# A change to a kernel

A Trainium2 kernel in Tile for eight cores. Each change is traced through the code before it is run; then its result is given, and at the end why.

## The inputs

From the reference program:

~~~python
kernel_name = 'mk_prb_d1_jaxref_r4_cb0548'
~~~

The reference program's inputs, by name, type and shape, before any split over the cores:

~~~text
L0_attn_hidden_states: bfloat16 [2, 4096, 256]
L0_attn_W_in: bfloat16 [256, 1288]
L0_attn_conv_w: bfloat16 [768, 4]
L0_attn_conv_b: bfloat16 [768]
L0_attn_dt_bias: bfloat16 [8]
L0_attn_A_log: bfloat16 [8]
L0_attn_D: bfloat16 [8]
L0_attn_rms_w: bfloat16 [512]
L0_attn_W_out: bfloat16 [512, 256]
L0_attn_ln_g: bfloat16 [256]
L0_attn_ln_b: bfloat16 [256]
L0_ffn_weight: bfloat16 [256, 256]
L0_ffn_aux_weight1: bfloat16 [256, 256]
L0_ffn_aux_weight2: bfloat16 [256, 256]
L0_ffn_bias: bfloat16 [256]
~~~

## The kernel

This version passes the check below.

~~~python
import numpy as np
import concourse.bass as bass
from concourse import mybir
from concourse.replica_groups import get_cc_xor_peer_info
F32 = mybir.dt.float32
BF16 = mybir.dt.bfloat16
ACT = mybir.ActivationFunctionType
ALU = mybir.AluOpType
ET = mybir.EngineType
PSUM = bass.MemoryType.PSUM
P = 128
NC = 8
T = P * NC
DM = 256
NH = 8
EPS = 1e-5
def input_shard_spec():
    return {}
def bc(ap, axis, n):
    return ap.unsqueeze(axis).to_broadcast(
        list(ap.shape[:axis]) + [n] + list(ap.shape[axis:])
    )
def heads(ap):
    return ap.rearrange("p (t q two) -> p t q two", t=4, two=2)
def per_head(ap):
    return ap.rearrange("p (t two) -> p t two", two=2).unsqueeze(2).to_broadcast([ap.shape[0], 4, 64, 2])
def kernel(tc, ins, outs):
    nc = tc.nc
    out = outs[0]
    pfx = "L0_attn_"
    hs = ins[pfx + "hidden_states"][:, :, :].rearrange("b t d -> (b t) d")
    w_in = ins[pfx + "W_in"]
    mask_tab = nc.inline_tensor(
        np.array([0, 1, 1, 1, 0, 1, 1, 1], dtype=np.float32).reshape(8, 1), name="halo_mask"
    )
    ecs_dram = nc.dram_tensor("ecs_dram", [64, P], BF16)
    import contextlib
    with contextlib.ExitStack() as st:
        cp = st.enter_context(tc.sbuf_pool(name="cp", bufs=1))
        wk = st.enter_context(tc.sbuf_pool(name="wk", bufs=2))
        ps_big = st.enter_context(tc.psum_pool(name="ps_big", bufs=3))
        ps_st = st.enter_context(tc.psum_pool(name="ps_st", bufs=2))
        ps_sm = st.enter_context(tc.psum_pool(name="ps_sm", bufs=2))
        ps_ms = st.enter_context(tc.psum_pool(name="ps_ms", bufs=1))
        srecv = cp.tile([P, 3, 528], BF16, name="srecv")
        recv = cp.tile([P, 7, NC, DM], BF16, name="recv")
        nc.vector.memset(srecv[:], 0.0)
        cc = st.enter_context(
            tc.collective(
                replica_groups=[list(range(8))],
                shared_outs=[srecv[:], recv[:]],
                sems=1 + NC,
            )
        )
        pid = nc.sync.partition_id()
        x_sb = cp.tile([P, NC + 1, DM], BF16, name="x_sb")
        nc.vector.memset(x_sb[:, NC, :], 0.0)
        xv = hs[bass.ds(pid * T, T), :].rearrange("(c p) d -> p c d", p=P)
        nc.sync.dma_start(out=x_sb[:, 0:4, :], in_=xv[:, 0:4, :])
        nc.sync.dma_start(out=x_sb[:, 4:8, :], in_=xv[:, 4:8, :])
        hp_ = nc.sync.snap((pid * T + (2 * 4096 - 3)) % (2 * 4096))
        nc.sync.dma_start(out=x_sb[0:3, NC, :], in_=hs[bass.ds(hp_, 3), :])
        hmask = cp.tile([P, 1], F32, name="hmask")
        nc.sync.dma_start(out=hmask[0:3, :], in_=mask_tab[bass.ds(pid, 1), :].to_broadcast([3, 1]))
        alog = cp.tile([P, NH], BF16, name="alog")
        nc.scalar.dma_start(out=alog[:], in_=ins[pfx + "A_log"][:].unsqueeze(0).to_broadcast([P, NH]))
        dtb = cp.tile([P, NH], BF16, name="dtb")
        nc.scalar.dma_start(out=dtb[:], in_=ins[pfx + "dt_bias"][:].unsqueeze(0).to_broadcast([P, NH]))
        convw = cp.tile([P, 6, 4], BF16, name="convw")
        nc.scalar.dma_start(out=convw[:], in_=ins[pfx + "conv_w"][:, :].rearrange("(t p) k -> p t k", p=P))
        convb = cp.tile([P, 2], BF16, name="convb")
        nc.scalar.dma_start(out=convb[:], in_=ins[pfx + "conv_b"][512:768].rearrange("(t p) -> p t", p=P))
        w_sb = cp.tile([P, 2, 1288], BF16, name="w_sb")
        wv = w_in[:, :].rearrange("(k p) n -> p k n", p=P)
        nc.scalar.dma_start(out=w_sb[:, :, 512:1288], in_=wv[:, :, 512:1288])
        cbx = cp.tile([P, 512], BF16, name="cbx")
        nc.vector.memset(cbx[:], 0.0)
        nc.sync.dma_start(out=cbx[0:1, :], in_=ins[pfx + "conv_b"][0:512].unsqueeze(0))
        dsb = cp.tile([P, NH], BF16, name="dsb")
        nc.sync.dma_start(out=dsb[:], in_=ins[pfx + "D"][:].unsqueeze(0).to_broadcast([P, NH]))
        nc.sync.dma_start(out=w_sb[:, :, 0:512], in_=wv[:, :, 0:512])
        ffw = cp.tile([P, 3, 2, DM], BF16, name="ffw")
        for i, nm in enumerate(["L0_ffn_weight", "L0_ffn_aux_weight1", "L0_ffn_aux_weight2"]):
            nc.sync.dma_start(out=ffw[:, i], in_=ins[nm][:, :].rearrange("(k p) n -> p k n", p=P))
        wo_sb = cp.tile([P, 4, DM], BF16, name="wo_sb")
        nc.sync.dma_start(out=wo_sb[:], in_=ins[pfx + "W_out"][:, :].rearrange("(k p) n -> p k n", p=P))
        rmsw = cp.tile([P, 4], BF16, name="rmsw")
        nc.sync.dma_start(out=rmsw[:], in_=ins[pfx + "rms_w"][:].rearrange("(t p) -> p t", p=P))
        g_bc = cp.tile([P, DM], BF16, name="g_bc")
        nc.sync.dma_start(out=g_bc[:], in_=ins[pfx + "ln_g"][:].unsqueeze(0).to_broadcast([P, DM]))
        b_bc = cp.tile([P, DM], BF16, name="b_bc")
        nc.sync.dma_start(out=b_bc[:], in_=ins[pfx + "ln_b"][:].unsqueeze(0).to_broadcast([P, DM]))
        fbias = cp.tile([P, DM], BF16, name="fbias")
        nc.vector.memset(fbias[:], 0.0)
        nc.sync.dma_start(out=fbias[0:1, :], in_=ins["L0_ffn_bias"][:].unsqueeze(0))
        ones = cp.tile([P, P], BF16, name="ones")
        nc.vector.memset(ones[:], 1.0)
        ident = cp.tile([P, P], BF16, name="ident")
        nc.gpsimd.affine_select(out=ident[:], in_=ones[:], pattern=[[-1, P]], compare_op=ALU.is_equal,
                                fill=0.0, base=0, channel_multiplier=1)
        triu = cp.tile([P, P], BF16, name="triu")
        nc.gpsimd.affine_select(out=triu[:], in_=ones[:], pattern=[[1, P]], compare_op=ALU.is_ge,
                                fill=0.0, base=0, channel_multiplier=-1)
        slow = cp.tile([P, P], BF16, name="slow")
        nc.gpsimd.affine_select(out=slow[:], in_=ones[:], pattern=[[-1, P]], compare_op=ALU.is_gt,
                                fill=0.0, base=0, channel_multiplier=1)
        e0 = cp.tile([P, P], BF16, name="e0")
        nc.gpsimd.affine_select(out=e0[:], in_=ones[:], pattern=[[0, P]], compare_op=ALU.is_equal,
                                fill=0.0, base=0, channel_multiplier=1)
        inv512 = cp.tile([P, 1], BF16, name="inv512")
        nc.vector.memset(inv512[:], 1.0 / 512.0)
        epsc = cp.tile([P, 1], F32, name="epsc")
        nc.vector.memset(epsc[:], EPS)
        cdiag = cp.tile([P, 6, 4, P], BF16, name="cdiag")
        order = [4, 0, 1, 2, 3]
        for t in order + [5]:
            nc.gpsimd.affine_select(out=cdiag[:, t], in_=bc(convw[:, t, :], 2, P), pattern=[[0, 4], [-1, P]],
                                    compare_op=ALU.is_equal, fill=0.0, base=0, channel_multiplier=1)
        dident = cp.tile([P, NH, P], BF16, name="dident")
        warm = ps_ms.tile([P, 512], F32, name="warm", tag="ms")
        wrhs = cp.tile([P, 512], BF16, name="wrhs")
        nc.vector.memset(wrhs[:], 0.0)
        for i in range(16):
            nc.tensor.matmul(warm[:], lhsT=ones[:], rhs=wrhs[:], start=True, stop=True)
        nc.scalar.preload_act_table_set("natural_log_exp_and_others")
        ms1 = st.enter_context(contextlib.ExitStack())
        ms1.enter_context(tc.manual_schedule(engines={ET.Activation, ET.DVE}))
        st6 = cp.tile([P, NC + 1, 6], F32, name="st6")
        mv = cp.tile([P, NC + 1, 2], F32, name="mv")
        rstd = cp.tile([P, NC + 1], F32, name="rstd")
        nbias = cp.tile([P, NC + 1], F32, name="nbias")
        xn = cp.tile([P, NC + 1, DM], BF16, name="xn")
        xnT = cp.tile([P, 2, T], BF16, name="xnT")
        xnTh = cp.tile([P, 2, 4], BF16, name="xnTh")
        def ln_norm(eng, c):
            eng.tensor_scalar(out=xn[:, c, :], in0=x_sb[:, c, :], scalar1=mv[:, c, 0:1],
                              scalar2=rstd[:, c:c + 1], op0=ALU.subtract, op1=ALU.mult)
        def ln_stats(cs):
            for c in cs:
                nc.vector.bn_stats(out=st6[:, c, :], in_=x_sb[:, c, :])
            for c in cs:
                nc.vector.bn_aggr(out=mv[:, c, :], in_=st6[:, c, :])
        def ln_rstd(lo, hi):
            nc.scalar.activation(rstd[:, lo:hi], mv[:, lo:hi, 1], ACT.Ln, bias=epsc[:])
            nc.scalar.activation(rstd[:, lo:hi], rstd[:, lo:hi], ACT.Exp, scale=-0.5)
        def ln_apply(lo):
            hi = lo + 4
            nc.vector.scalar_tensor_tensor(out=nbias[:, lo:hi], in0=mv[:, lo:hi, 0], scalar=-1.0, in1=rstd[:, lo:hi],
                                           op0=ALU.mult, op1=ALU.mult)
            ln_norm(nc.vector, lo)
            ln_norm(nc.vector, lo + 1)
            ln_norm(nc.vector, lo + 3)
            nc.scalar.activation(xn[:, lo + 2, :], x_sb[:, lo + 2, :], ACT.Identity, bias=nbias[:, lo + 2:lo + 3],
                                 scale=rstd[:, lo + 2:lo + 3])
        def xn_transpose(hf):
            for k in range(2):
                pt = ps_sm.tile([P, 512], BF16, name="pt", tag="sm")
                for j in range(4):
                    nc.tensor.transpose(pt[:, j * P:(j + 1) * P], xn[:, hf * 4 + j, k * P:(k + 1) * P], ident[:])
                nc.scalar.copy(xnT[:, k, hf * 512:(hf + 1) * 512], pt[:])
        ln_stats([0, 1, 2, 3])
        ln_rstd(0, 4)
        ln_stats([4, 5])
        ln_apply(0)
        xn_transpose(0)
        ln_stats([6, 7, NC])
        ln_rstd(4, 9)
        nc.vector.tensor_mul(rstd[0:3, NC:NC + 1], rstd[0:3, NC:NC + 1], hmask[0:3, :])
        ln_apply(4)
        ln_norm(nc.vector, NC)
        aexp = cp.tile([P, NH], F32, name="aexp")
        nc.scalar.activation(aexp[:], alog[:], ACT.Exp)
        xn_transpose(1)
        pth = ps_sm.tile([P, 2, 4], BF16, name="pth", tag="sm")
        for k in range(2):
            nc.tensor.transpose(pth[:, k, :], xn[:, NC, k * P:(k + 1) * P], ident[:, 0:4])
        nc.vector.tensor_copy(xnTh[:], pth[:])
        pre = cp.tile([P, 6, T + 4], BF16, name="pre")
        act = cp.tile([P, 2, T], BF16, name="act")
        convbf = cp.tile([P, 2], F32, name="convbf")
        nc.vector.tensor_copy(convbf[:], convb[:])
        def pre_proj(hf, t):
            pp = ps_big.tile([P, 512], F32, name="pp", tag="big")
            for k in range(2):
                nc.tensor.matmul(pp[:], lhsT=w_sb[:, k, 512 + t * P:512 + (t + 1) * P],
                                 rhs=xnT[:, k, hf * 512:(hf + 1) * 512], start=(k == 0), stop=(k == 1))
            dst = pre[:, t, 4 + hf * 512:4 + (hf + 1) * 512]
            nc.scalar.copy(dst, pp[:])
        def conv(hf, t):
            pc = ps_big.tile([P, 512], F32, name="pc", tag="big")
            for k in range(4):
                nc.tensor.matmul(pc[:], lhsT=cdiag[:, t, k, :],
                                 rhs=pre[:, t, 1 + k + hf * 512:1 + k + hf * 512 + 512],
                                 start=(k == 0), stop=(k == 3))
            nc.scalar.activation(act[:, t - 4, hf * 512:(hf + 1) * 512], pc[:], ACT.Silu, bias=convbf[:, t - 4:t - 3])
        php = ps_sm.tile([P, 6, 4], F32, name="php", tag="sm")
        for t in range(6):
            for k in range(2):
                nc.tensor.matmul(php[:, t, :], lhsT=w_sb[:, k, 512 + t * P:512 + (t + 1) * P], rhs=xnTh[:, k, :],
                                 start=(k == 0), stop=(k == 1))
        nc.vector.tensor_copy(pre[:, :, 1:4], php[:, :, 0:3])
        dtp = ps_sm.tile([P, NC, NH], F32, name="dtp", tag="sm")
        for c in range(NC):
            for k in range(2):
                nc.tensor.matmul(dtp[:, c, :], lhsT=xnT[:, k, c * P:(c + 1) * P], rhs=w_sb[:, k, 1280:1288],
                                 start=(k == 0), stop=(k == 1))
        pre_proj(0, order[0])
        pre_proj(0, order[1])
        dtr = cp.tile([P, NC, NH], F32, name="dtr")
        nc.vector.tensor_tensor(out=dtr[:], in0=dtp[:], in1=bc(dtb[:], 1, NC), op=ALU.add)
        dta = cp.tile([P, NC * NH], F32, name="dta")
        dtf = dtr[:].rearrange("p c h -> p (c h)")
        nc.vector.scalar_tensor_tensor(out=dta[:], in0=dtf, scalar=-1.0, in1=dtf, op0=ALU.mult, op1=ALU.min)
        nc.scalar.activation(dta[:], dta[:], ACT.Exp)
        nc.scalar.activation(dta[:], dta[:], ACT.Ln, bias=1.0)
        pre_proj(0, order[2])
        pre_proj(0, order[3])
        wst = cp.tile([P, 4, 6], F32, name="wst")
        wmv = cp.tile([P, 4, 2], F32, name="wmv")
        for t in range(2):
            nc.vector.bn_stats(out=wst[:, t, :], in_=wo_sb[:, t, :])
        dt = cp.tile([P, NC, NH], BF16, name="dt")
        nc.vector.scalar_tensor_tensor(out=dta[:], in0=dtf, scalar=0.0, in1=dta[:], op0=ALU.max, op1=ALU.add)
        dA = cp.tile([P, NC, NH], BF16, name="dA")
        nc.vector.scalar_tensor_tensor(out=dA[:], in0=dta[:].rearrange("p (c h) -> p c h", h=NH), scalar=-1.0,
                                       in1=bc(aexp[:], 1, NC), op0=ALU.mult, op1=ALU.mult)
        nc.vector.tensor_copy(dt[:].rearrange("p c h -> p (c h)"), dta[:])
        dAf = dA[:].rearrange("p c h -> p (c h)")
        cums = ps_sm.tile([P, 5, 64], F32, name="cums", tag="sm")
        nc.tensor.matmul(cums[:, 0, :], lhsT=slow[:], rhs=dAf, start=True, stop=True)
        nc.tensor.matmul(cums[:, 1, :], lhsT=ones[:], rhs=dAf, start=True, stop=True)
        for c in range(NC):
            nc.tensor.matmul(cums[:, 2, c * NH:64], lhsT=ones[:], rhs=bc(dA[:, c, :], 1, NC - c), start=(c == 0),
                             stop=(c == NC - 1), skip_group_check=True)
        for t in range(2, 4):
            nc.vector.bn_stats(out=wst[:, t, :], in_=wo_sb[:, t, :])
        for t in range(4):
            nc.vector.bn_aggr(out=wmv[:, t, :], in_=wst[:, t, :])
        nc.tensor.matmul(cums[0:64, 3:5, :], lhsT=dAf, rhs=triu[:], start=True, stop=True)
        decs = cp.tile([P, 3, NC, NH], BF16, name="decs")
        nc.scalar.activation(decs[:].rearrange("p a c h -> p (a c h)"), cums[:, 0:3, :].rearrange("p a n -> p (a n)"),
                             ACT.Exp)
        dec, cumd = decs[:, 1], decs[:, 2]
        ecs = cp.tile([64, P], BF16, name="ecs")
        nc.scalar.activation(ecs[:], cums[0:64, 3:5, :].rearrange("p a n -> p (a n)"), ACT.Exp)
        fdec = cp.tile([P, NC, NH], BF16, name="fdec")
        nc.vector.tensor_tensor(out=fdec[:].rearrange("p c h -> p (c h)"), in0=decs[:, 0].rearrange("p c h -> p (c h)"),
                                in1=dta[:], op=ALU.mult)
        ssend = cp.tile([P, 528], BF16, name="ssend")
        nc.vector.tensor_copy(ssend[:, 512:528].bitcast(F32), cums[:, 2, 56:64])
        rmsf = cp.tile([P, 4], F32, name="rmsf")
        nc.vector.tensor_copy(rmsf[:], rmsw[:])
        woc = cp.tile([P, 4, DM], BF16, name="woc")
        for t in range(4):
            nc.vector.tensor_scalar(out=woc[:, t, :], in0=wo_sb[:, t, :], scalar1=wmv[:, t, 0:1],
                                    scalar2=rmsf[:, t:t + 1], op0=ALU.subtract, op1=ALU.mult)
        pre_proj(0, order[4])
        ms1.close()
        st.enter_context(tc.manual_schedule(engines={ET.Activation}))
        nc.gpsimd.affine_select(out=dident[:], in_=bc(dsb[:], 2, P), pattern=[[0, NH], [-1, P]],
                                compare_op=ALU.is_equal, fill=0.0, base=0, channel_multiplier=1)
        nc.sync.dma_start(out=ecs_dram[:, :], in_=ecs[:])
        ecsb = cp.tile([P, NC, NH, P], BF16, name="ecsb")
        nc.sync.dma_start(out=ecsb[:].rearrange("p c h l -> p (c h l)"),
                          in_=ecs_dram[:, :].rearrange("a b -> (a b)").unsqueeze(0).to_broadcast([P, 64 * P]))
        xtok = cp.tile([P, NC, 512], BF16, name="xtok")
        xdt = cp.tile([P, NC, 512], BF16, name="xdt")
        btok = cp.tile([P, NC, P], BF16, name="btok")
        sl = cp.tile([P, NC - 1, 512], BF16, name="sl")
        def b_tok(hf):
            pb = ps_sm.tile([P, 512], BF16, name="pb", tag="sm")
            for j in range(4):
                nc.tensor.transpose(pb[:, j * P:(j + 1) * P], act[:, 0, (hf * 4 + j) * P:(hf * 4 + j + 1) * P], ident[:])
            nc.scalar.copy(btok[:, hf * 4:hf * 4 + 4, :].rearrange("p c n -> p (c n)"), pb[:])
        def conv_x(c):
            px = ps_st.tile([P, 512], F32, name="px", tag="st")
            nc.tensor.matmul(px[:], lhsT=e0[:], rhs=cbx[:], start=True, stop=False, skip_group_check=True)
            for t in range(4):
                for k in range(4):
                    nc.tensor.matmul(px[:, t * P:(t + 1) * P], lhsT=pre[:, t, 1 + k + c * P:1 + k + (c + 1) * P],
                                     rhs=cdiag[:, t, k, :], start=False, stop=(k == 3), skip_group_check=True)
            nc.scalar.activation(xtok[:, c, :].rearrange("p (t q two) -> p t two q", t=4, two=2),
                                 px[:].rearrange("p (t two q) -> p t two q", t=4, two=2), ACT.Silu)
        def state_chunk(c):
            xf = wk.tile([P, 512], BF16, name="xf")
            nc.vector.tensor_tensor(out=heads(xf[:]), in0=heads(xtok[:, c, :]), in1=per_head(fdec[:, c, :]), op=ALU.mult)
            nc.gpsimd.tensor_tensor(out=heads(xdt[:, c, :]), in0=heads(xtok[:, c, :]), in1=per_head(dt[:, c, :]),
                                    op=ALU.mult)
            pst = ps_st.tile([P, 512], F32, name="pst", tag="st")
            nc.tensor.matmul(pst[:], lhsT=btok[:, c, :], rhs=xf[:], start=True, stop=True)
            if c == 0:
                nc.scalar.copy(sl[:, 0, :], pst[:])
                return
            sn = sl[:, c, :] if c < NC - 1 else ssend[:, 0:512]
            sd = wk.tile([P, 512], BF16, name="sd")
            nc.vector.tensor_tensor(out=heads(sd[:]), in0=heads(sl[:, c - 1, :]), in1=per_head(dec[:, c, :]), op=ALU.mult)
            nc.vector.tensor_tensor(out=sn, in0=sd[:], in1=pst[:], op=ALU.add)
        zs = cp.tile([P, 4, T], BF16, name="zs")
        def z_proj(hf, t):
            pz = ps_big.tile([P, 512], F32, name="pz", tag="big")
            for k in range(2):
                nc.tensor.matmul(pz[:], lhsT=w_sb[:, k, t * P:(t + 1) * P], rhs=xnT[:, k, hf * 512:(hf + 1) * 512],
                                 start=(k == 0), stop=(k == 1))
            nc.scalar.activation(zs[:, t, hf * 512:(hf + 1) * 512], pz[:], ACT.Silu)
        fT = cp.tile([P, 2, DM], BF16, name="fT")
        uT = cp.tile([P, 2, DM], BF16, name="uT")
        fw = cp.tile([P, 2, DM], BF16, name="fw")
        def ffn_w(step):
            if step == 0:
                ptw = ps_sm.tile([P, 2, DM], BF16, name="ptw", tag="sm")
                for i in range(2):
                    for j in range(2):
                        nc.tensor.transpose(ptw[:, j, i * P:(i + 1) * P], ffw[:, 0, i, j * P:(j + 1) * P], ident[:])
                nc.scalar.copy(fT[:], ptw[:])
            elif step == 1:
                pu = ps_sm.tile([P, 2, DM], F32, name="pu", tag="sm")
                for e in range(2):
                    for k in range(2):
                        nc.tensor.matmul(pu[:, e, :], lhsT=ffw[:, 1, k, e * P:(e + 1) * P], rhs=fT[:, k, :],
                                         start=(k == 0), stop=(k == 1))
                nc.scalar.copy(uT[:], pu[:])
            else:
                pu2 = ps_sm.tile([P, 2, DM], F32, name="pu2", tag="sm")
                for i in range(2):
                    for k in range(2):
                        nc.tensor.matmul(pu2[:, i, :], lhsT=uT[:, k, i * P:(i + 1) * P], rhs=ffw[:, 2, k, :],
                                         start=(k == 0), stop=(k == 1))
                nc.scalar.copy(fw[:], pu2[:])
        tsum = cp.tile([P, NC, DM], BF16, name="tsum")
        def ffn(c):
            pf = ps_sm.tile([P, 2, DM], F32, name="pf", tag="sm")
            for j in range(2):
                nc.tensor.matmul(pf[:, j, :], lhsT=e0[:], rhs=fbias[:], start=True, stop=False)
                for k in range(2):
                    nc.tensor.matmul(pf[:, j, :], lhsT=xnT[:, k, (c + j) * P:(c + j + 1) * P], rhs=fw[:, k, :],
                                     start=False, stop=(k == 1))
            th = wk.tile([P, 2, DM], BF16, name="th")
            nc.scalar.activation(th[:], pf[:], ACT.Tanh)
            nc.gpsimd.tensor_tensor(out=tsum[:, c:c + 2], in0=tsum[:, c:c + 2], in1=th[:], op=ALU.add)
        gm = cp.tile([P, NC, P], BF16, name="gm")
        cdec = ecsb
        def g_half(hf):
            pg = ps_sm.tile([P, 4, P], F32, name="pg", tag="sm")
            for j in range(4):
                c = hf * 4 + j
                nc.tensor.matmul(pg[:, j, :], lhsT=act[:, 0, c * P:(c + 1) * P], rhs=act[:, 1, c * P:(c + 1) * P],
                                 start=True, stop=True)
            nc.vector.tensor_tensor(out=gm[:, hf * 4:hf * 4 + 4, :], in0=pg[:], in1=bc(triu[:], 1, 4), op=ALU.mult)
        def c_decay(c):
            nc.vector.tensor_tensor(out=cdec[:, c], in0=ecsb[:, c], in1=bc(act[:, 1, c * P:(c + 1) * P], 1, NH),
                                    op=ALU.mult)
        conv(0, 4)
        b_tok(0)
        conv_x(0)
        pre_proj(1, 4)
        conv_x(1)
        state_chunk(0)
        pre_proj(1, 0)
        conv_x(2)
        state_chunk(1)
        pre_proj(1, 1)
        pre_proj(1, 2)
        conv_x(3)
        state_chunk(2)
        pre_proj(1, 3)
        conv(1, 4)
        state_chunk(3)
        b_tok(1)
        conv_x(4)
        conv_x(5)
        state_chunk(4)
        pre_proj(0, 5)
        conv_x(6)
        state_chunk(5)
        pre_proj(1, 5)
        conv_x(7)
        state_chunk(6)
        conv(0, 5)
        state_chunk(7)
        conv(1, 5)
        for arm in tc.SwitchCoreId([ET.Pool], n=128):
            rank = arm.logical % 8
            q = rank % 4
            for q2 in range(q + 1, 4):
                peer = get_cc_xor_peer_info(arm.logical, q ^ q2, node_id_4=arm.node_id_4)
                cc.remote_dma(srecv[:, q, :], ssend[:], remote_sem=cc.sems[0], pid=peer.peer_pid,
                              routing_id=peer.peer_routing_id, dma_engine_mask=peer.peer_dma_mask)
            inc = 0
            for q2 in range(q):
                peer_l = arm.logical ^ q ^ q2
                inc += bin(get_cc_xor_peer_info(peer_l, q ^ q2, node_id_4=arm.node_id_4).peer_dma_mask).count("1")
            if inc:
                cc.wait_inc(cc.sems[0], inc, acquire=[srecv[:]])
        for step in range(3):
            ffn_w(step)
        dAtri = cp.tile([P, NC, NH, P], BF16, name="dAtri")
        def tri(c):
            nc.gpsimd.affine_select(out=dAtri[:, c], in_=bc(dA[:, c, :], 2, P), pattern=[[0, NH], [1, P]],
                                    compare_op=ALU.is_ge, fill=0.0, base=0, channel_multiplier=-1)
        tri(0)
        tri(1)
        for c in range(NC):
            nc.gpsimd.tensor_tensor(out=tsum[:, c], in0=x_sb[:, c, :], in1=b_bc[:], op=ALU.add)
        g_half(0)
        g_half(1)
        for t in range(4):
            z_proj(0, t)
        for c in range(2):
            c_decay(c)
        for t in range(4):
            z_proj(1, t)
        for c in range(0, NC, 2):
            ffn(c)
            if c + 2 < NC:
                tri(c + 2)
                tri(c + 3)
        nc.scalar.preload_act_table_set("natural_log_exp_and_others")
        mms = {}
        ys = {}
        pos = {}
        hcs = {}
        obuf = cp.tile([P, NC, DM], BF16, name="obuf")
        sI = cp.tile([P, NC, 512], BF16, name="sI")
        msum = ps_ms.tile([P, 512], F32, name="msum", tag="ms")
        r1 = cp.tile([P, NC], F32, name="r1")
        r2 = cp.tile([P, NC], F32, name="r2")
        ss2 = cp.tile([P, NC], F32, name="ss2")
        def decay_matrix(c):
            mm = wk.tile([P, NH, P], BF16, name="mm", bufs=3)
            for i in range(2):
                seg = ps_big.tile([P, 4, P], F32, name="seg", tag="big")
                nc.tensor.matmul(seg[:], lhsT=slow[:], rhs=dAtri[:, c, 4 * i:4 * i + 4, :], start=True, stop=True)
                ee = wk.tile([P, 4, P], BF16, name="ee")
                nc.scalar.activation(ee[:], seg[:], ACT.Exp)
                nc.vector.tensor_tensor(out=mm[:, 4 * i:4 * i + 4, :], in0=ee[:], in1=bc(gm[:, c, :], 1, 4), op=ALU.mult)
            mms[c] = mm
        def init_state():
            drx = cp.tile([P, 3, NH], BF16, name="drx")
            nc.scalar.activation(drx[:, 1:3], srecv[:, 1:3, 512:528].bitcast(F32), ACT.Exp)
            s0 = sI[:, 0, :]
            ta = wk.tile([P, 512], BF16, name="ta")
            nc.vector.tensor_tensor(out=heads(ta[:]), in0=heads(srecv[:, 0, 0:512]), in1=per_head(drx[:, 1]), op=ALU.mult)
            nc.vector.tensor_tensor(out=ta[:], in0=ta[:], in1=srecv[:, 1, 0:512], op=ALU.add)
            nc.vector.tensor_tensor(out=heads(ta[:]), in0=heads(ta[:]), in1=per_head(drx[:, 2]), op=ALU.mult)
            nc.vector.tensor_tensor(out=s0, in0=ta[:], in1=srecv[:, 2, 0:512], op=ALU.add)
        def y_chunk(c):
            if c:
                nc.vector.tensor_tensor(out=heads(sI[:, c, :]), in0=heads(sI[:, 0, :]), in1=per_head(cumd[:, c - 1]),
                                        op=ALU.mult)
            py = ps_st.tile([P, 4, P], F32, name="py", tag="st")
            mm = mms.pop(c)
            def o(h):
                return py[64 * (h % 2):64 * (h % 2) + 64, h // 2, :]
            for h in range(NH):
                nc.tensor.matmul(o(h), lhsT=heads(xtok[:, c, :])[:, h // 2, :, h % 2], rhs=dident[:, h, :],
                                 start=(h < 2), stop=False, skip_group_check=True)
            for h in range(NH):
                nc.tensor.matmul(o(h), lhsT=heads(xdt[:, c, :])[:, h // 2, :, h % 2], rhs=mm[:, h, :], start=False,
                                 stop=False, skip_group_check=True)
            if c:
                for h in range(NH):
                    nc.tensor.matmul(o(h), lhsT=heads(sl[:, c - 1, :])[:, h // 2, :, h % 2], rhs=cdec[:, c, h, :],
                                     start=False, stop=False, skip_group_check=True)
            for h in range(NH):
                nc.tensor.matmul(o(h), lhsT=heads(sI[:, c, :])[:, h // 2, :, h % 2], rhs=cdec[:, c, h, :],
                                 start=False, stop=True, skip_group_check=True)
            y = wk.tile([P, 4, P], BF16, name="y")
            nc.vector.tensor_tensor(out=y[:], in0=py[:], in1=zs[:, :, c * P:(c + 1) * P], op=ALU.mult)
            ysq = wk.tile([P, 4, P], BF16, name="ysq")
            nc.scalar.activation(ysq[:], y[:], ACT.Square)
            if c % 2 == 0:
                pos[c // 2] = ps_sm.tile([P, 2, DM], F32, name="po", tag="sm")
            po = pos[c // 2][:, c % 2, :]
            for t in range(4):
                nc.tensor.matmul(po, lhsT=y[:, t, :], rhs=woc[:, t, :], start=(t == 0), stop=(t == 3))
            for t in range(4):
                nc.tensor.matmul(msum[:, c:c + 1], lhsT=ysq[:, t, :], rhs=inv512[:], start=(t == 0), stop=(t == 3))
        def norm_a(p):
            rr = r1[:, 2 * p:2 * p + 2]
            nc.scalar.activation(rr, msum[:, 2 * p:2 * p + 2], ACT.Ln, bias=epsc[:])
            nc.scalar.activation(rr, rr, ACT.Exp, scale=-0.5)
            for j in range(2):
                c = 2 * p + j
                hcs[c] = wk.tile([P, DM], BF16, name="hc", bufs=4)
                nc.vector.scalar_tensor_tensor(out=hcs[c][:], in0=pos[p][:, j, :], scalar=r1[:, c:c + 1],
                                               in1=xn[:, c, :], op0=ALU.mult, op1=ALU.add)
        def norm_b(p):
            for j in range(2):
                c = 2 * p + j
                hsq = wk.tile([P, DM], BF16, name="hsq")
                nc.scalar.activation(hsq[:], hcs[c][:], ACT.Square, scale=1.0 / 16.0, accum_out=ss2[:, c:c + 1])
        def norm_c(p):
            rr = r2[:, 2 * p:2 * p + 2]
            nc.scalar.activation(rr, ss2[:, 2 * p:2 * p + 2], ACT.Ln, bias=epsc[:])
            nc.scalar.activation(rr, rr, ACT.Exp, scale=-0.5)
            for j in range(2):
                c = 2 * p + j
                uu = wk.tile([P, DM], BF16, name="uu")
                nc.vector.scalar_tensor_tensor(out=uu[:], in0=hcs[c][:], scalar=r2[:, c:c + 1], in1=g_bc[:],
                                               op0=ALU.mult, op1=ALU.mult)
                nc.vector.tensor_tensor(out=obuf[:, c, :], in0=uu[:], in1=tsum[:, c, :], op=ALU.add)
        decay_matrix(0)
        decay_matrix(1)
        init_state()
        for i in range(NC + 3):
            if i + 2 < NC:
                decay_matrix(i + 2)
                c_decay(i + 2)
            if i % 2 == 0 and 2 <= i <= NC:
                norm_a(i // 2 - 1)
            if i < NC:
                y_chunk(i)
            if i % 2 == 0 and 2 <= i <= NC:
                norm_b(i // 2 - 1)
            if i % 2 == 1 and 3 <= i:
                norm_c((i - 3) // 2)
        ov = out[:, :, :].rearrange("b t d -> (b t) d").rearrange("(r c p) d -> p r c d", r=8, p=P)
        for arm in tc.SwitchCoreId([ET.Pool, ET.SP], n=128):
            rank = arm.logical % 8
            base = arm.logical - rank
            if rank:
                peer = get_cc_xor_peer_info(arm.logical, rank, node_id_4=arm.node_id_4)
                for c in range(NC):
                    cc.remote_dma(recv[:, rank - 1, c, :], obuf[:, c, :], remote_sem=cc.sems[1 + c], pid=peer.peer_pid,
                                  routing_id=peer.peer_routing_id, dma_engine_mask=peer.peer_dma_mask)
            else:
                inc = sum(
                    bin(get_cc_xor_peer_info(base + r, r, node_id_4=arm.node_id_4).peer_dma_mask).count("1")
                    for r in range(1, 8)
                )
                for c in range(NC):
                    nc.sync.dma_start(out=ov[:, 0, c, :], in_=obuf[:, c, :])
                    cc.wait_inc(cc.sems[1 + c], inc, acquire=[recv[:, :, c, :]])
                    nc.sync.dma_start(out=ov[:, 1:8, c, :], in_=recv[:, :, c, :])
~~~

## The check

Each version is built for the chip and then run in the instruction-level simulator with its race detector on. The run must end, and the outputs must be finite and agree with the reference within bounds. A version can fail by a data race, a semaphore race, a deadlock, NaN or inf, wrong values, a read of memory that it has not written, or a refusal by the build. The simulator fills memory that was never written with NaN and refuses most reads of bytes that still belong to an earlier tile. Tile gives a tile its slot at its first write; tiles of one tag take their slots in the order in which the code first writes them, while other ready work may be reordered; a deadlock over slots is found when the kernel is built.

## Change 1, to the kernel above

~~~diff
--- before.py
+++ after.py
@@ -66,8 +66,10 @@
         nc.scalar.dma_start(out=alog[:], in_=ins[pfx + "A_log"][:].unsqueeze(0).to_broadcast([P, NH]))
         dtb = cp.tile([P, NH], BF16, name="dtb")
         nc.scalar.dma_start(out=dtb[:], in_=ins[pfx + "dt_bias"][:].unsqueeze(0).to_broadcast([P, NH]))
-        convw = cp.tile([P, 6, 4], BF16, name="convw")
-        nc.scalar.dma_start(out=convw[:], in_=ins[pfx + "conv_w"][:, :].rearrange("(t p) k -> p t k", p=P))
+        convw = cp.tile([P, 6, 2, 4], BF16, name="convw")
+        cwv = ins[pfx + "conv_w"][:, :].rearrange("(t b c) k -> c t b k", b=2, c=64)
+        for sh in range(2):
+            nc.scalar.dma_start(out=convw[64 * sh:64 * sh + 64], in_=cwv)
         convb = cp.tile([P, 2], BF16, name="convb")
         nc.scalar.dma_start(out=convb[:], in_=ins[pfx + "conv_b"][512:768].rearrange("(t p) -> p t", p=P))
         w_sb = cp.tile([P, 2, 1288], BF16, name="w_sb")
@@ -111,11 +113,15 @@
         nc.vector.memset(inv512[:], 1.0 / 512.0)
         epsc = cp.tile([P, 1], F32, name="epsc")
         nc.vector.memset(epsc[:], EPS)
-        cdiag = cp.tile([P, 6, 4, P], BF16, name="cdiag")
+        cdiag = cp.tile([P, 6, 2, 2, 64], BF16, name="cdiag")
         order = [4, 0, 1, 2, 3]
-        for t in order + [5]:
-            nc.gpsimd.affine_select(out=cdiag[:, t], in_=bc(convw[:, t, :], 2, P), pattern=[[0, 4], [-1, P]],
-                                    compare_op=ALU.is_equal, fill=0.0, base=0, channel_multiplier=1)
+        for ts in (slice(4, 6), slice(0, 2), slice(2, 4)):
+            for sh in range(2):
+                pr = slice(64 * sh, 64 * sh + 64)
+                nc.gpsimd.affine_select(
+                    out=cdiag[pr, ts].rearrange("p t b k c -> p (t b k) c"),
+                    in_=convw[pr, ts].rearrange("p t b (k two) -> p (t b k) two", two=2)[:, :, sh:sh + 1].to_broadcast([64, 8, 64]),
+                    pattern=[[0, 8], [-1, 64]], compare_op=ALU.is_equal, fill=0.0, base=0, channel_multiplier=1)
         dident = cp.tile([P, NH, P], BF16, name="dident")
         warm = ps_ms.tile([P, 512], F32, name="warm", tag="ms")
         wrhs = cp.tile([P, 512], BF16, name="wrhs")
@@ -186,12 +192,19 @@
                                  rhs=xnT[:, k, hf * 512:(hf + 1) * 512], start=(k == 0), stop=(k == 1))
             dst = pre[:, t, 4 + hf * 512:4 + (hf + 1) * 512]
             nc.scalar.copy(dst, pp[:])
+        stk = cp.tile([P, 6, 2, T + 4], BF16, name="stk")
+        def stack(ts, j0, j1):
+            for b in range(2):
+                for sh in range(2):
+                    nc.sync.dma_start(out=stk[64 * sh:64 * sh + 64, ts, b, j0:j1],
+                                      in_=pre[64 * b:64 * b + 64, ts, j0 + sh:j1 + sh])
         def conv(hf, t):
             pc = ps_big.tile([P, 512], F32, name="pc", tag="big")
-            for k in range(4):
-                nc.tensor.matmul(pc[:], lhsT=cdiag[:, t, k, :],
-                                 rhs=pre[:, t, 1 + k + hf * 512:1 + k + hf * 512 + 512],
-                                 start=(k == 0), stop=(k == 3))
+            for p in range(2):
+                for b in range(2):
+                    nc.tensor.matmul(pc[64 * b:64 * b + 64, :], lhsT=cdiag[:, t, b, p, :],
+                                     rhs=stk[:, t, b, 1 + 2 * p + hf * 512:1 + 2 * p + hf * 512 + 512],
+                                     start=(p == 0), stop=(p == 1), skip_group_check=True)
             nc.scalar.activation(act[:, t - 4, hf * 512:(hf + 1) * 512], pc[:], ACT.Silu, bias=convbf[:, t - 4:t - 3])
         php = ps_sm.tile([P, 6, 4], F32, name="php", tag="sm")
         for t in range(6):
@@ -255,14 +268,13 @@
             nc.vector.tensor_scalar(out=woc[:, t, :], in0=wo_sb[:, t, :], scalar1=wmv[:, t, 0:1],
                                     scalar2=rmsf[:, t:t + 1], op0=ALU.subtract, op1=ALU.mult)
         pre_proj(0, order[4])
+        stack(slice(4, 5), 0, 515)
+        stack(slice(0, 4), 0, 515)
         ms1.close()
         st.enter_context(tc.manual_schedule(engines={ET.Activation}))
         nc.gpsimd.affine_select(out=dident[:], in_=bc(dsb[:], 2, P), pattern=[[0, NH], [-1, P]],
                                 compare_op=ALU.is_equal, fill=0.0, base=0, channel_multiplier=1)
-        nc.sync.dma_start(out=ecs_dram[:, :], in_=ecs[:])
         ecsb = cp.tile([P, NC, NH, P], BF16, name="ecsb")
-        nc.sync.dma_start(out=ecsb[:].rearrange("p c h l -> p (c h l)"),
-                          in_=ecs_dram[:, :].rearrange("a b -> (a b)").unsqueeze(0).to_broadcast([P, 64 * P]))
         xtok = cp.tile([P, NC, 512], BF16, name="xtok")
         xdt = cp.tile([P, NC, 512], BF16, name="xdt")
         btok = cp.tile([P, NC, P], BF16, name="btok")
@@ -276,9 +288,11 @@
             px = ps_st.tile([P, 512], F32, name="px", tag="st")
             nc.tensor.matmul(px[:], lhsT=e0[:], rhs=cbx[:], start=True, stop=False, skip_group_check=True)
             for t in range(4):
-                for k in range(4):
-                    nc.tensor.matmul(px[:, t * P:(t + 1) * P], lhsT=pre[:, t, 1 + k + c * P:1 + k + (c + 1) * P],
-                                     rhs=cdiag[:, t, k, :], start=False, stop=(k == 3), skip_group_check=True)
+                for b in range(2):
+                    for p in range(2):
+                        nc.tensor.matmul(px[:, t * P + 64 * b:t * P + 64 * b + 64],
+                                         lhsT=stk[:, t, b, 1 + 2 * p + c * P:1 + 2 * p + (c + 1) * P],
+                                         rhs=cdiag[:, t, b, p, :], start=False, stop=(p == 1), skip_group_check=True)
             nc.scalar.activation(xtok[:, c, :].rearrange("p (t q two) -> p t two q", t=4, two=2),
                                  px[:].rearrange("p (t two q) -> p t two q", t=4, two=2), ACT.Silu)
         def state_chunk(c):
@@ -349,35 +363,48 @@
         def c_decay(c):
             nc.vector.tensor_tensor(out=cdec[:, c], in0=ecsb[:, c], in1=bc(act[:, 1, c * P:(c + 1) * P], 1, NH),
                                     op=ALU.mult)
+        for t in order:
+            pre_proj(1, t)
+        stack(slice(4, 5), 515, 1027)
+        stack(slice(0, 4), 515, 1027)
+        nc.sync.dma_start(out=ecs_dram[:, :], in_=ecs[:])
+        nc.sync.dma_start(out=ecsb[:].rearrange("p c h l -> p (c h l)"),
+                          in_=ecs_dram[:, :].rearrange("a b -> (a b)").unsqueeze(0).to_broadcast([P, 64 * P]))
+        ffn_w(0)
+        nc.scalar.preload_act_table_set("silu_and_others")
+        z_proj(0, 0)
+        z_proj(0, 1)
+        ffn_w(1)
         conv(0, 4)
         b_tok(0)
+        z_proj(0, 2)
         conv_x(0)
-        pre_proj(1, 4)
+        ffn_w(2)
         conv_x(1)
         state_chunk(0)
-        pre_proj(1, 0)
+        z_proj(0, 3)
         conv_x(2)
         state_chunk(1)
-        pre_proj(1, 1)
-        pre_proj(1, 2)
+        pre_proj(0, 5)
         conv_x(3)
         state_chunk(2)
-        pre_proj(1, 3)
+        pre_proj(1, 5)
+        stack(slice(5, 6), 0, 1027)
         conv(1, 4)
         state_chunk(3)
         b_tok(1)
         conv_x(4)
+        z_proj(1, 0)
         conv_x(5)
         state_chunk(4)
-        pre_proj(0, 5)
+        z_proj(1, 1)
         conv_x(6)
         state_chunk(5)
-        pre_proj(1, 5)
+        z_proj(1, 2)
         conv_x(7)
         state_chunk(6)
-        conv(0, 5)
+        z_proj(1, 3)
         state_chunk(7)
-        conv(1, 5)
         for arm in tc.SwitchCoreId([ET.Pool], n=128):
             rank = arm.logical % 8
             q = rank % 4
@@ -391,8 +418,6 @@
                 inc += bin(get_cc_xor_peer_info(peer_l, q ^ q2, node_id_4=arm.node_id_4).peer_dma_mask).count("1")
             if inc:
                 cc.wait_inc(cc.sems[0], inc, acquire=[srecv[:]])
-        for step in range(3):
-            ffn_w(step)
         dAtri = cp.tile([P, NC, NH, P], BF16, name="dAtri")
         def tri(c):
             nc.gpsimd.affine_select(out=dAtri[:, c], in_=bc(dA[:, c, :], 2, P), pattern=[[0, NH], [1, P]],
@@ -401,32 +426,31 @@
         tri(1)
         for c in range(NC):
             nc.gpsimd.tensor_tensor(out=tsum[:, c], in0=x_sb[:, c, :], in1=b_bc[:], op=ALU.add)
+        conv(0, 5)
+        conv(1, 5)
+        ffn(0)
         g_half(0)
+        ffn(2)
         g_half(1)
-        for t in range(4):
-            z_proj(0, t)
-        for c in range(2):
+        ffn(4)
+        ffn(6)
+        for c in range(2, NC):
+            tri(c)
+        for c in range(NC):
             c_decay(c)
-        for t in range(4):
-            z_proj(1, t)
-        for c in range(0, NC, 2):
-            ffn(c)
-            if c + 2 < NC:
-                tri(c + 2)
-                tri(c + 3)
         nc.scalar.preload_act_table_set("natural_log_exp_and_others")
         mms = {}
         ys = {}
         pos = {}
         hcs = {}
         obuf = cp.tile([P, NC, DM], BF16, name="obuf")
-        sI = cp.tile([P, NC, 512], BF16, name="sI")
+        sI = pre[:].rearrange("p t j -> p (t j)")[:, 0:NC * 512].rearrange("p (c j) -> p c j", c=NC)
         msum = ps_ms.tile([P, 512], F32, name="msum", tag="ms")
         r1 = cp.tile([P, NC], F32, name="r1")
         r2 = cp.tile([P, NC], F32, name="r2")
         ss2 = cp.tile([P, NC], F32, name="ss2")
         def decay_matrix(c):
-            mm = wk.tile([P, NH, P], BF16, name="mm", bufs=3)
+            mm = dAtri[:, c]
             for i in range(2):
                 seg = ps_big.tile([P, 4, P], F32, name="seg", tag="big")
                 nc.tensor.matmul(seg[:], lhsT=slow[:], rhs=dAtri[:, c, 4 * i:4 * i + 4, :], start=True, stop=True)
@@ -443,10 +467,10 @@
             nc.vector.tensor_tensor(out=ta[:], in0=ta[:], in1=srecv[:, 1, 0:512], op=ALU.add)
             nc.vector.tensor_tensor(out=heads(ta[:]), in0=heads(ta[:]), in1=per_head(drx[:, 2]), op=ALU.mult)
             nc.vector.tensor_tensor(out=s0, in0=ta[:], in1=srecv[:, 2, 0:512], op=ALU.add)
+            for c in range(1, NC):
+                eng = nc.vector if c < 3 else nc.gpsimd
+                eng.tensor_tensor(out=heads(sI[:, c, :]), in0=heads(s0), in1=per_head(cumd[:, c - 1]), op=ALU.mult)
         def y_chunk(c):
-            if c:
-                nc.vector.tensor_tensor(out=heads(sI[:, c, :]), in0=heads(sI[:, 0, :]), in1=per_head(cumd[:, c - 1]),
-                                        op=ALU.mult)
             py = ps_st.tile([P, 4, P], F32, name="py", tag="st")
             mm = mms.pop(c)
             def o(h):
@@ -505,7 +529,6 @@
         for i in range(NC + 3):
             if i + 2 < NC:
                 decay_matrix(i + 2)
-                c_decay(i + 2)
             if i % 2 == 0 and 2 <= i <= NC:
                 norm_a(i // 2 - 1)
             if i < NC:
~~~

### Trace

1. The diff, hunk by hunk.
   - `convw` becomes [P, 6, 2, 4], loaded twice from `cwv`, once per partition half.
   - `cdiag` becomes [P, 6, 2, 2, 64], filled by six Pool `affine_select` calls on half-partition ranges.
   - New `stk` [P, 6, 2, 1028] and `stack`, which issues four SP DMAs from `pre`. `conv` makes two matmuls into each half of `pc`.
   - `stack(..., 0, 515)` is called twice before `ms1.close()`. The `ecs_dram` round trip moves later.
   - `conv_x` takes `lhsT` from `stk` and writes 64-column pieces of `px`.
   - The schedule is reordered: the second half of `pre_proj` comes first, followed by `stack(..., 515, 1027)`, `ffn_w`, `z_proj` and a table preload. `stack(slice(5, 6), 0, 1027)` follows later.
   - `ffn_w` leaves its old place. `conv(·, 5)`, `ffn`, `tri` and all eight `c_decay` calls move.
   - `sI` becomes a view of `pre`, and `mm` a view of `dAtri`.
   - `init_state` now fills sI[1..7], on DVE for 1 and 2 and on Pool for 3 to 7. The per-chunk write and the per-iteration `c_decay` are removed.

2. Weight layout. `cwv` is "c t b k" with sizes 64, 6, 2, 4, matching `convw[64*sh:64*sh+64]`. The view `"p t b (k two) -> p (t b k) two"` over two values of t has 2·2·2 = 8 rows, and `sh:sh+1` picks tap 2·kk+sh. Strides 8, 4 and 2 merge, as do 256, 128 and 64 in `cdiag`. The slices 4:6, 0:2 and 2:4 cover every t. The pattern `[[0, 8], [-1, 64]]` with base 0 needs the channel number to count from the instruction's first partition for sh=1. If it does, row 64·sh+c holds tap 2p+sh on diagonal c; the printed lines show no counter-evidence.

3. Convolution arithmetic. `stack` gives stk[64·sh+c, t, b, j] = pre[64·b+c, t, j+sh]. `conv` reads column 1+2p+n, hence `pre` column 1+(2p+sh)+n with tap 2p+sh. Taps 0 to 3 are covered once, for channel 64b+c. In `conv_x`, token n lands at output column t·128+64b+c, the same channel. Values agree.

4. PSUM groups. `pc[64*b:64*b+64]` covers quadrants 0-1 for b=0 and 2-3 for b=1. The Trainium skill's PSUM page says `first_mm` clears only the bank on quadrants written, so the start for b=1 leaves b=0's sum intact. `conv_x` starts only on the full-width bias matmul, and later writes accumulate. No bits are lost.

5. Column bounds. For hf=0 `conv` reaches 1+2+512 = 515 exclusive, and `conv_x(3)` also reaches 515. The first stack ends at 515, reading `pre` up to 516 for sh=1; pre_proj(0, t) wrote 4:516. For hf=1 the limit is 1027, and the sh=1 source ends at 1028, exactly the width of `pre`. The upper ends close.

6. Who wrote the lower ends? The call `stack(slice(4, 5), 0, 515)` with sh=0 executes `in_=pre[64 * b:64 * b + 64, ts, j0 + sh:j1 + sh]`, source columns 0 to 514. Writes to `pre` are `nc.vector.tensor_copy(pre[:, :, 1:4], php[:, :, 0:3])` and `dst = pre[:, t, 4 + hf * 512:4 + (hf + 1) * 512]`. Their union is 1:1028. No memset of `pre` exists, and the `sI` view writes the buffer only in `init_state`, after these DMAs. Column 0 is therefore unwritten when read.

7. Does another line make that harmless? For sh=1 the source starts at 1, which is written. For sh=0 the two bytes copied into `stk` column 0 go unused arithmetically: `conv` and `conv_x` begin at column 1. Final values would not be contaminated. The DMA is nevertheless a read of never-written bytes, on all 128 source partitions over the two b values, and the stated check counts such a read as failure. The old code began at `1 + k`, so it never touched column 0. `stack(slice(0, 4), 0, 515)` and `stack(slice(5, 6), 0, 1027)` repeat it.

8. SBUF space, in bytes per partition with 32-byte rounding. `stk` adds 24672. Removed: 8192 for `sI`, 6144 for three `mm`, 3072 from `cdiag`; `convw` grows by 32. The `cp` tiles total:
   - communication and input: srecv 3168, recv 28672, x_sb 4608, w_sb 5152;
   - weights and constants: cbx 1024, ffw 3072, wo_sb 2048, three biases/gains 1536, five masks 1280, cdiag 3072, dident 2048, wrhs 1024;
   - activations: xn 4608, xnT 4096, pre 12352, act 4096, stk 24672;
   - state: ssend 1056, woc 2048, ecsb 16384, xtok and xdt 16384, btok 2048, sl 7168;
   - tail: zs 8192, fT/uT/fw 3072, tsum 4096, gm 2048, dAtri 16384, obuf 4096;
   - small tiles 2752.
   
   These make 192256. `wk` is nine groups: seven of 2048 (xf, sd, th, ee, ta, y, ysq), hc 2048, and hsq with uu 2048, together 18432. The sum is 210688 against about 212,800 usable: about 2,100 to spare.

9. The aliases. `sI` takes 4096 of 6168 elements; its writes follow every `stack` read in program order on the same tile, so Tile orders write after read. `mm[:, 4 * i:4 * i + 4, :]` overwrites the slice the `seg` matmul read, and depends on `ee`, made from that matmul. Pool's products for c≥3 read and write SBUF only, legal for that engine.

10. Slots and moved work. The four PSUM tags keep 3, 2, 2 and 1 banks. Activation runs in code order, and each evacuation follows its own matmuls; `conv(0, 4)` needs only the earlier stacks, and `conv(0, 5)` follows `stack(slice(5, 6), ...)`. `ffn_w` 0 to 2 precede `ffn(0)`. The `ecs_dram` write still precedes its read, and `c_decay` follows both plus `conv(·, 5)`. No cycle appears. Whether `silu_and_others` names a valid set, the Trainium skill does not say.

11. Weighing. Arithmetic, space, aliases and slots hold. The fault certain on every schedule is the sh=0 read of `pre` column 0. It should be met as an unwritten read at the first `stack`; a NaN report there would be a different label for those bytes. A pass remains possible only if a plain copy of unused bytes is tolerated.

Verdict before the run: it reads memory that it has not written, or goes out of bounds (chance of passing: 34 in 100).

### Result

The version read memory that it had not written, or went out of bounds.

~~~text
concourse.bass_interp.WorkerFailure: Worker process crashed during simulation: 1 (exit code 1), 2 (exit code 1), 3 (exit code 1), 4 (exit code 1), 5 (exit code 1), 6 (exit code 1), 7 (exit code 1), 8 (exit code 1)
Worker 1 raised RuntimeError: Attempt to read data for sbuf tensor pre_274 (id: 41) accessed memory that's partially uninitialized
(The other workers' errors are in this exception's `raised`, and on stderr.)
~~~

## Trying a fix

Step 6 found this fault: the tensor `pre_274` in the message is `pre`, "partially uninitialized" at column 0, which the sh=0 copies of the first `stack` read. A repair must start the source at column 1; step 7 names the same slip in the other two calls.

~~~diff
--- before.py
+++ after.py
@@ -269,6 +269,6 @@
                                     scalar2=rmsf[:, t:t + 1], op0=ALU.subtract, op1=ALU.mult)
         pre_proj(0, order[4])
-        stack(slice(4, 5), 0, 515)
-        stack(slice(0, 4), 0, 515)
+        stack(slice(4, 5), 1, 515)
+        stack(slice(0, 4), 1, 515)
         ms1.close()
         st.enter_context(tc.manual_schedule(engines={ET.Activation}))
@@ -390,5 +390,5 @@
         state_chunk(2)
         pre_proj(1, 5)
-        stack(slice(5, 6), 0, 1027)
+        stack(slice(5, 6), 1, 1027)
         conv(1, 4)
         state_chunk(3)
~~~

Sources now span columns 1 to 515 or 1 to 1027, all written by the halo copy and `pre_proj`. Column 0 of `stk` stays unwritten, but `conv` and `conv_x` start at column 1. No space or count changes. The remaining risk is a fault hidden behind the first: the channel numbering of `affine_select` on the upper half, or the aliases of `pre` and `dAtri`. Both look sound, so a pass is likely. Chance of passing: 86 in 100.

The patched version passed the check.

The run confirms that no checked read of unwritten memory remains in the patched version, which was not run on a chip. The patch cures the fault: the read itself is gone, and no overlap or part of the change is given up. "A repair must start the source at column 1" is too strong, since a memset of column 0 of `pre` would also serve. No run tested the third call's edit alone.

## Why change 1 failed

The deciding rule, that a DMA's read of unwritten SBUF bytes fails even when the bytes go unused, comes from the stated check and the error. Before the change the convolutions read `pre` directly, from `1 + k` upward, and every column from there on had a writer.

On a chip only stale bytes would be copied into an unused `stk` column, by the code's own indices; only the checker objects (not run).

The trace in hindsight. The trace's verdict was right, and step 6 decided it. The result settles the doubt left in step 11, whether a plain copy of unused bytes is tolerated: it is refused, as an unwritten read and not as NaN.

Step 2 left open whether `affine_select` counts channels from the instruction's first partition. The patched version keeps those calls and passes, so in the simulator that doubt closes, as does the `silu_and_others` doubt of step 10.

Step 8 is false in "`wk` is nine groups: seven of 2048": with `hc`, `hsq` and `uu` beside the seven there are ten. Its sum of 18432 stands: seven times 2048, plus 2048, plus twice 1024.

To carry over. When a DMA that copies whole ranges replaces reads that began at an offset, compare its whole source range, for each shift, with the union of the earlier writes to that buffer: a column nobody uses still fails the check if nobody wrote it.
